# A change to a kernel

A Trainium2 kernel in Tile for eight cores. Each change is traced through the code before it is run; then its result is given, and at the end why.

## The inputs

From the reference program:

~~~python
kernel_name = 'mk_xattn_ffn_d1_seqx_r8_371e19'
~~~

The reference program's inputs, by name, type and shape, before any split over the cores:

~~~text
x: bfloat16 [32, 64, 128]
ctx_1024: bfloat16 [32, 64, 128]
L0_xattn_Wq: bfloat16 [128, 128]
L0_xattn_bq: bfloat16 [128]
L0_xattn_Wk: bfloat16 [128, 128]
L0_xattn_bk: bfloat16 [128]
L0_xattn_Wv: bfloat16 [128, 128]
L0_xattn_bv: bfloat16 [128]
L0_ffn_gate_w: bfloat16 [128, 8]
L0_ffn_gate_b: bfloat16 [8]
L0_ffn_w1: bfloat16 [8, 128, 1024]
L0_ffn_b1: bfloat16 [8, 1024]
L0_ffn_w2: bfloat16 [8, 512, 128]
L0_ffn_b2: bfloat16 [8, 128]
~~~

## The kernel

This version passes the check below.

~~~python
import numpy as np
import ml_dtypes
import concourse.bass as bass
from concourse import mybir
F32 = mybir.dt.float32
BF = mybir.dt.bfloat16
ALU = mybir.AluOpType
ACTF = mybir.ActivationFunctionType
S = 64
D = 128
E = 8
def input_shard_spec():
    return {
        "x": (("core_a", "core_b", "hbm"), None, None),
        "ctx_1024": (("core_a", "core_b", "hbm"), None, None),
    }
def _consts():
    s = np.arange(S)
    lam = s / S
    alpha = float(np.clip(1.0 * (1.0 + 0.5 * (1.5 - 2.0) / 2.0), 0.1, 3.0))
    beta = 2 * 1 + 1 - 2 * 1.5
    wave = 1.0 + 0.1 * np.sin(alpha * lam) * np.cos(-2.0 * lam + beta * lam**2)
    sg = lambda z: 1.0 / (1.0 + np.exp(-z))
    gate = lambda z: 0.9 * 0.5 + 0.1 * sg(z)
    msc = 0.4 * gate(0.7) + 0.3 * gate(0.8) + 0.3 * gate(0.6)
    kidx = s.astype(np.float32) + np.float32(1e-10)
    filt = np.exp(1j * 1.5 * np.arctan(np.log(kidx.astype(np.float64))))
    f3 = filt**3
    f3 = (f3 + np.conj(f3[(-s) % S])) / 2
    th = 2 * np.pi * np.outer(s, s) / S
    tr, ti = np.cos(th), -np.sin(th)
    g = f3[:, None] * np.exp(1j * th) / S
    def blk(a):
        z = np.zeros((2 * S, 2 * S))
        z[:S, :S] = a
        z[S:, S:] = a
        return z
    t = np.concatenate([blk(tr), blk(ti)], 1)
    t_hi = t.astype(ml_dtypes.bfloat16)
    t_lo = (t - t_hi.astype(np.float64)).astype(ml_dtypes.bfloat16)
    gm = np.stack([blk(g.real), blk(g.imag), -blk(g.imag)], 1)
    eye = np.eye(32)
    z = np.zeros((32, 32))
    W, X, Y, Z = [np.concatenate([eye if i == j else z for j in range(4)], 0) for i in range(4)]
    a_re, a_im = (W, -X), (X, W)
    b_re, b_im = (Y, Z), (-Z, Y)
    ap_re, ap_im = (W, X), (-X, W)
    nb_re, nb_im = (-Y, Z), (-Z, -Y)
    left = [a_re, a_im, b_re, b_im, nb_re, nb_im, ap_re, ap_im]
    sl = np.concatenate([np.concatenate([c[0] for c in left], 1), np.concatenate([c[1] for c in left], 1)], 1)
    amat = np.eye(128)
    amat[127, :] = -1.0
    sel8 = np.zeros((8, 8, 128))
    for e in range(8):
        sel8[e, e] = 1.0
    wv = np.tile(wave, 2)[:, None]
    bf = lambda a: np.ascontiguousarray(a).astype(ml_dtypes.bfloat16)
    return dict(
        ca=np.concatenate([t_hi, t_lo, bf(np.eye(128))], 1),
        cb=np.concatenate([bf(sl), bf(amat)], 1),
        cf=np.concatenate([gm.reshape(128, 384), np.eye(128), wv], 1).astype(np.float32),
        sel8=bf(sel8), msc=float(msc),
    )
def kernel(tc, ins, outs):
    nc = tc.nc
    C = _consts()
    msc = C["msc"]
    NU = 3
    x_d, c_d, out_d = ins["x"], ins["ctx_1024"], outs[0]
    with tc.sbuf_pool(name="sb", bufs=1) as sb, tc.tile_pool(name="wk", bufs=3) as wk, \
            tc.psum_pool(name="ps", bufs=1) as ps:
        def bank(shape, name, dt=F32):
            return ps.tile(shape, dt, name=name, tag="bank", bufs=5)
        def wbank(shape, name, dt=F32):
            return ps.tile(shape, dt, name=name, tag="wp", bufs=2)
        def const(name, shape, dt, eng):
            h = nc.inline_tensor(np.ascontiguousarray(C[name]), name="cst_" + name)
            t = sb.tile(shape, dt, name=name)
            eng.dma_start(out=t[:], in_=h.ap() if hasattr(h, "ap") else h[:])
            return t
        xs = sb.tile([128, 2, D], BF, name="xs")
        cs = sb.tile([128, 2, D], BF, name="cs")
        nc.sync.dma_start(out=xs[:], in_=x_d[:, :, :].rearrange("(t b) s d -> (b s) t d", t=2))
        nc.scalar.dma_start(out=cs[:], in_=c_d[:, :, :].rearrange("(t b) s d -> (b s) t d", t=2))
        warm = sb.tile([128, 512], BF, name="warm")
        nc.vector.memset(warm[:], 0.0)
        tiny = sb.tile([128, 1], F32, name="tiny")
        nc.scalar.activation(out=tiny[:], in_=warm[:, 0:1], func=ACTF.Silu)
        ca = const("ca", [128, 640], BF, nc.sync)
        wqkv = sb.tile([128, 3, D], BF, name="wqkv")
        bqkv = sb.tile([128, 3], BF, name="bqkv")
        widx = {"k": 0, "v": 1, "q": 2}
        nc.scalar.dma_start(out=wqkv[:, 0, :], in_=ins["L0_xattn_Wk"][:, :])
        cb = const("cb", [128, 640], BF, nc.sync)
        nc.sync.dma_start(out=wqkv[:, 1, :], in_=ins["L0_xattn_Wv"][:, :])
        nc.sync.dma_start(out=wqkv[:, 2, :], in_=ins["L0_xattn_Wq"][:, :])
        for i, n in enumerate(("k", "v", "q")):
            nc.gpsimd.dma_start(out=bqkv[:, i:i + 1], in_=ins["L0_xattn_b" + n][:].rearrange("(p o) -> p o", o=1))
        cf = const("cf", [128, 513], F32, nc.sync)
        t2 = [ca[:, 0:256], ca[:, 256:512]]
        eyeb = ca[:, 512:640]
        selm, amat = cb[:, 0:512], cb[:, 512:640]
        gmr, gmi, gmn = cf[:, 0:128], cf[:, 128:256], cf[:, 256:384]
        eyef, wave = cf[:, 384:512], cf[:, 512:513]
        w1 = sb.tile([128, E, 1024], BF, name="w1")
        w1p = sb.tile([128, E, 1024], BF, name="w1p")
        w2 = sb.tile([128, E, 4, D], BF, name="w2")
        gwb = sb.tile([128, E], BF, name="gwb")
        gbb = sb.tile([128, E], BF, name="gbb")
        b2b = sb.tile([E, D], BF, name="b2b")
        def load_w1(e, n):
            nc.sync.dma_start(out=w1[:, e:e + n, :], in_=ins["L0_ffn_w1"][e:e + n, :, :].rearrange("e d f -> d e f"))
        def load_w2(e, n):
            nc.sync.dma_start(out=w2[:, e:e + n, :, :], in_=ins["L0_ffn_w2"][e:e + n, :, :].rearrange("e (p c) d -> p e c d", c=4))
        load_w1(0, 1)
        nc.sync.dma_start(out=w1p[127:128, :, :], in_=ins["L0_ffn_b1"][:, :].rearrange("(o e) f -> o e f", o=1))
        load_w1(1, 1)
        load_w2(0, 2)
        nc.sync.dma_start(out=gwb[:], in_=ins["L0_ffn_gate_w"][:, :])
        nc.sync.dma_start(out=gbb[:], in_=ins["L0_ffn_gate_b"][:].rearrange("(o e) -> o e", o=1).broadcast_to([128, E]))
        nc.sync.dma_start(out=b2b[:], in_=ins["L0_ffn_b2"][:, :])
        sel8 = const("sel8", [8, 8, 128], BF, nc.sync)
        for e in (2, 4, 6):
            load_w1(e, 2)
            load_w2(e, 2)
        half = sb.tile([128, 4], F32, name="half")
        nc.gpsimd.memset(half[:], 0.5)
        ones = sb.tile([128, 128], BF, name="ones")
        nc.gpsimd.memset(ones[:], 1.0)
        ytb = sb.tile([128, 256], BF, name="ytb")
        nc.gpsimd.memset(ytb[96:128, :], 1.0)
        bl = sb.tile([128, 3, 128], BF, name="bl")
        nc.gpsimd.memset(bl[:], 0.0)
        pwarm = wbank([128, 512], "pwarm")
        for _ in range(6):
            nc.tensor.matmul(pwarm[:], warm[:, 0:128], warm[:], start=True, stop=True)
        def stats(src, nm, ts, st, mv):
            for t in ts:
                nc.vector.bn_stats(out=st[:, t, :], in_=src[:, t, :])
                nc.vector.bn_aggr(out=mv[:, t, :], in_=st[:, t, :])
        st1 = sb.tile([128, 2, 6], F32, name="st1")
        mv1 = sb.tile([128, 2, 2], F32, name="mv1")
        stats(xs, "1", (0, 1), st1, mv1)
        rn = sb.tile([128, 4], F32, name="rn")
        r1 = sb.tile([128, 4], F32, name="r1")
        nc.vector.tensor_scalar(out=rn[:, 0:2], in0=mv1[:, :, 1], scalar1=1e-5, scalar2=None, op0=ALU.add)
        nc.vector.reciprocal(out=rn[:, 0:2], in_=rn[:, 0:2])
        nc.vector.scalar_tensor_tensor(out=rn[:, 2:4], in0=mv1[:, :, 1], scalar=128.0, in1=rn[:, 0:2], op0=ALU.mult, op1=ALU.mult)
        nc.gpsimd.tensor_tensor(out=r1[:], in0=rn[:], in1=half[:], op=ALU.pow)
        sv = sb.tile([128, 2], F32, name="sv")
        nc.scalar.activation(out=sv[:], in_=r1[:, 2:4], func=ACTF.Tanh, scale=0.5)
        nc.vector.tensor_scalar(out=sv[:], in0=sv[:], scalar1=-1.95, scalar2=-1.95, op0=ALU.mult, op1=ALU.add)
        for _ in range(10):
            nc.vector.scalar_tensor_tensor(out=sv[:], in0=sv[:], scalar=3.9, in1=sv[:], op0=ALU.add, op1=ALU.mult)
        aw = sb.tile([128, 2], F32, name="aw")
        nc.vector.tensor_scalar(out=aw[:], in0=sv[:], scalar1=0.1 / 3.9, scalar2=-0.95, op0=ALU.mult, op1=ALU.add)
        nc.vector.scalar_tensor_tensor(out=aw[:], in0=aw[:], scalar=wave, in1=r1[:, 0:2], op0=ALU.mult, op1=ALU.mult)
        for b in range(2):
            nc.gpsimd.tensor_scalar(out=bl[:, :, 64 * b:64 * b + 1], in0=bqkv[:].rearrange("p (i o) -> p i o", o=1),
                                    scalar1=64.0, scalar2=0.0, op0=ALU.mult, op1=ALU.add)
        t32 = sb.tile([128, 256], F32, name="t32")
        nc.gpsimd.tensor_tensor(out=t32[:], in0=t2[0], in1=t2[1], op=ALU.add)
        pu = bank([128, 2, 256], "puc")
        for t in range(2):
            nc.tensor.matmul(pu[:, t, :], cs[:, t, :], t2[0], start=True, stop=False)
            nc.tensor.matmul(pu[:, t, :], cs[:, t, :], t2[1], start=False, stop=True)
        uc = sb.tile([128, 2, 256], F32, name="uc")
        nc.scalar.mul(out=uc[:, 0], in_=pu[:, 0], mul=msc)
        nc.vector.tensor_scalar(out=uc[:, 1], in0=pu[:, 1], scalar1=msc, scalar2=None, op0=ALU.mult)
        pxt = bank([128, 2, 128], "pxt", BF)
        for t in range(2):
            nc.tensor.transpose(pxt[:, t, :], xs[:, t, :], eyeb)
        xt = sb.tile([128, 2, 128], BF, name="xt")
        nc.scalar.copy(out=xt[:], in_=pxt[:])
        wkv = sb.tile([128, 2, 384], F32, name="wkv")
        pwk = bank([128, 2, 256], "pwk")
        nc.tensor.matmul(pwk[:].rearrange("p r c -> p (r c)"), wqkv[:, 0, :], selm, start=True, stop=True)
        nc.scalar.copy(out=wkv[:, :, 0:256], in_=pwk[:])
        pwv = bank([128, 2, 128], "pwv")
        nc.tensor.matmul(pwv[:], wqkv[:, 1, :], selm.rearrange("p (r c) -> p r c", r=2)[:, :, 0:128], start=True, stop=True)
        nc.scalar.copy(out=wkv[:, :, 256:384], in_=pwv[:])
        wq = sb.tile([128, 512], BF, name="wq")
        pwq = bank([128, 512], "pwq")
        nc.tensor.matmul(pwq[:], wqkv[:, 2, :], selm, start=True, stop=True)
        nc.scalar.copy(out=wq[:], in_=pwq[:])
        pkv, vs, ms = [], [], []
        for t in range(2):
            p = bank([128, 384], "pkv%d" % t)
            for ri in range(2):
                nc.tensor.matmul(p[:], uc[:, t, 128 * ri:128 * ri + 128], wkv[:, ri, :], start=ri == 0, stop=False, skip_group_check=True)
            nc.tensor.matmul(p[:, 0:256], bl[:, 0, :], selm[:, 0:256], start=False, stop=False, skip_group_check=True)
            nc.tensor.matmul(p[:, 256:384], bl[:, 1, :], selm[:, 0:128], start=False, stop=True, skip_group_check=True)
            v = sb.tile([128, 128], F32, name="vs%d" % t)
            nc.scalar.copy(out=v[:], in_=p[:, 256:384])
            pkv.append(p)
            vs.append(v)
        pcs = bank([128, 512], "pcs")
        nc.tensor.matmul(pcs[:], ones[:], wq[:], start=True, stop=True)
        csum = sb.tile([128, 512], F32, name="csum")
        nc.scalar.copy(out=csum[:], in_=pcs[:])
        xw = sb.tile([128, 2, 512], F32, name="xw")
        for t in range(2):
            p = bank([128, 512], "pxw%d" % t)
            nc.tensor.matmul(p[:], xt[:, t, :], wq[:], start=True, stop=True)
            nc.vector.scalar_tensor_tensor(out=xw[:, t, :], in0=csum[:], scalar=mv1[:, t, 0:1], in1=p[:], op0=ALU.mult, op1=ALU.subtract)
        def products(left, right, t, nm):
            pr = wk.tile([128, 2, 2, 128], F32, name="pr" + nm, tag="pr")
            for ri in range(2):
                nc.vector.tensor_tensor(
                    out=pr[:, ri].rearrange("p a (j c) -> p a j c", c=32),
                    in0=left.rearrange("p (a j c) -> p a j c", a=2, c=32),
                    in1=right.rearrange("p (a r c) -> p a r c", a=2, r=2)[:, :, ri, :].unsqueeze(2).broadcast_to([128, 2, 4, 32]),
                    op=ALU.mult)
            sm = wk.tile([128, 2, 2, 2, 32], F32, name="sm" + nm, tag="sm")
            nc.vector.tensor_tensor(out=sm[:].rearrange("p r q i c -> p r (q i c)"), in0=pr[:, :, 0, :], in1=pr[:, :, 1, :], op=ALU.add)
            res = wk.tile([128, 2, 2, 32], F32, name="res" + nm, tag="res" + nm[0])
            nc.vector.tensor_tensor(out=res[:, :, 0, :], in0=sm[:, 0, :, 0, :], in1=sm[:, 1, :, 1, :], op=ALU.subtract)
            nc.vector.tensor_tensor(out=res[:, :, 1, :], in0=sm[:, 0, :, 1, :], in1=sm[:, 1, :, 0, :], op=ALU.add)
            return res
        ts = sb.tile([128, 2, 256], F32, name="ts")
        nc.vector.tensor_scalar(out=ts[:, 0, :], in0=t32[:], scalar1=aw[:, 0:1], scalar2=None, op0=ALU.mult)
        nc.scalar.activation(out=ts[:, 1, :], in_=t32[:], func=ACTF.Copy, scale=aw[:, 1:2])
        for t in range(2):
            ms.append(products(pkv[t][:, 0:256], vs[t][:], t, "m%d" % t))
        def fold(e):
            for j in range(2):
                p = wbank([128, 512], "pfw")
                nc.tensor.matmul(p[:], amat, w1[:, e, 512 * j:512 * j + 512], start=True, stop=True)
                nc.scalar.copy(out=w1p[0:127, e, 512 * j:512 * j + 512], in_=p[0:127, :])
        fold(0)
        x2 = sb.tile([128, 2, D], F32, name="x2")
        st2 = sb.tile([128, 2, 6], F32, name="st2")
        mv2 = sb.tile([128, 2, 2], F32, name="mv2")
        r2 = sb.tile([128, 2], F32, name="r2")
        y = sb.tile([128, 2, D], F32, name="y")
        ytf = sb.tile([128, 256], F32, name="ytf")
        pq = []
        for t in range(2):
            p = bank([128, 256], "pq%d" % t)
            for ri in range(2):
                nc.tensor.matmul(p[:], ts[:, t, 128 * ri:128 * ri + 128], xw[:, t, 256 * ri:256 * ri + 256], start=ri == 0, stop=False)
            nc.tensor.matmul(p[:], bl[:, 2, :], selm[:, 0:256], start=False, stop=True)
            pq.append(p)
        for t in range(2):
            dq = products(pq[t][:], ms[t][:].rearrange("p a r c -> p (a r c)"), t, "d%d" % t)
            pa = bank([128, 128], "patt%d" % t)
            o4 = pa[:].rearrange("p (a i c) -> p a i c", a=2, i=2)
            nc.tensor.matmul(pa[:], gmr, dq[:].rearrange("p a r c -> p (a r c)"), start=True, stop=False, skip_group_check=True)
            nc.tensor.matmul(o4[:, :, 0, :], gmn, dq[:, :, 1, :], start=False, stop=False, skip_group_check=True)
            nc.tensor.matmul(o4[:, :, 1, :], gmi, dq[:, :, 0, :], start=False, stop=True, skip_group_check=True)
            nc.vector.tensor_tensor(out=x2[:, t, 0:96], in0=pa[:, 0:96], in1=xs[:, t, 0:96], op=ALU.add)
            nc.vector.tensor_tensor(out=x2[:, t, 96:128], in0=xs[:, t, 96:128], in1=pa[:, 96:128], op=ALU.subtract)
            stats(x2, "2", (t,), st2, mv2)
            nc.vector.tensor_scalar(out=r2[:, t:t + 1], in0=mv2[:, t, 1:2], scalar1=1e-5, scalar2=None, op0=ALU.add)
            nc.vector.reciprocal(out=r2[:, t:t + 1], in_=r2[:, t:t + 1])
            nc.gpsimd.tensor_tensor(out=r2[:, t:t + 1], in0=r2[:, t:t + 1], in1=half[:, 0:1], op=ALU.pow)
            nc.vector.tensor_scalar(out=y[:, t, :], in0=x2[:, t, :], scalar1=mv2[:, t, 0:1], scalar2=r2[:, t:t + 1],
                                    op0=ALU.subtract, op1=ALU.mult)
            pyt = bank([128, 128], "pyt%d" % t)
            nc.tensor.transpose(pyt[:], y[:, t, :], eyef)
            nc.scalar.copy(out=ytb[0:127, 128 * t:128 * t + 128], in_=pyt[0:127, :])
            nc.vector.tensor_copy(out=ytf[:, 128 * t:128 * t + 128], in_=pyt[:])
        gwf = sb.tile([128, E], F32, name="gwf")
        nc.gpsimd.tensor_copy(out=gwf[:], in_=gwb[:])
        plg = wbank([128, 2, E], "plg")
        for t in range(2):
            nc.tensor.matmul(plg[:, t, :], ytf[:, 128 * t:128 * t + 128], gwf[:], start=True, stop=True)
        lg = sb.tile([128, 2, E], F32, name="lg")
        nc.vector.tensor_tensor(out=lg[:], in0=plg[:], in1=gbb[:].unsqueeze(1).broadcast_to([128, 2, E]), op=ALU.add)
        mx = sb.tile([128, 2, 8], F32, name="mx")
        for t in range(2):
            nc.vector.max(out=mx[:, t, :], in_=lg[:, t, :])
        dl = sb.tile([128, 2], F32, name="dl")
        nc.vector.tensor_tensor(out=dl[:], in0=mx[:, :, 0], in1=mx[:, :, 1], op=ALU.subtract)
        thd = sb.tile([128, 2], F32, name="thd")
        nc.scalar.activation(out=thd[:], in_=dl[:], func=ACTF.Tanh, scale=0.5)
        hs = sb.tile([128, 2, E], F32, name="hs")
        e1 = sb.tile([128, 2, E], F32, name="e1")
        nc.vector.tensor_tensor(out=hs[:], in0=lg[:], in1=mx[:, :, 1:2].broadcast_to([128, 2, E]), op=ALU.is_ge)
        nc.vector.tensor_tensor(out=e1[:], in0=lg[:], in1=mx[:, :, 0:1].broadcast_to([128, 2, E]), op=ALU.is_equal)
        nc.vector.scalar_tensor_tensor(out=e1[:], in0=hs[:], scalar=-0.5, in1=e1[:], op0=ALU.mult, op1=ALU.add)
        nc.vector.tensor_scalar(out=hs[:], in0=hs[:], scalar1=0.5, scalar2=None, op0=ALU.mult)
        G = sb.tile([128, 2, E], F32, name="G")
        pgt = wbank([8, 2, 128], "pgt")
        for t in range(2):
            nc.vector.scalar_tensor_tensor(out=G[:, t, :], in0=e1[:, t, :], scalar=thd[:, t:t + 1], in1=hs[:, t, :], op0=ALU.mult, op1=ALU.add)
            nc.tensor.transpose(pgt[:, t, :], G[:, t, :], eyef)
        gtb = sb.tile([8, 256], BF, name="gtb")
        nc.scalar.copy(out=gtb[:], in_=pgt[:].rearrange("e t s -> e (t s)"))
        gB = sb.tile([128, E, 256], BF, name="gB")
        yG = sb.tile([128, E, 256], BF, name="yG")
        pos = ps.tile([128, 2, 128], F32, name="pos")
        acc = sb.tile([128, 2, D], F32, name="acc")
        mine = sb.tile([128, 2, D], BF, name="mine")
        first = [True]
        acts = {}
        def up(e):
            act = wk.tile([128, 4, 256], BF, name="act", tag="act")
            wv = w1p[:, e, :].rearrange("d (h p c) -> d h p c", h=2, c=4)
            for j in range(2):
                pg = bank([128, 2, 256], "pg")
                for c in range(2):
                    nc.tensor.matmul(pg[:, c, :], wv[:, 1, :, 2 * j + c], ytb[:], start=True, stop=True)
                sg = wk.tile([128, 2, 256], BF, name="sg", tag="sg")
                nc.scalar.activation(out=sg[:], in_=pg[:], func=ACTF.Silu)
                px = bank([128, 2, 256], "px")
                for c in range(2):
                    nc.tensor.matmul(px[:, c, :], wv[:, 0, :, 2 * j + c], ytb[:] if e < NU else yG[:, e, :], start=True, stop=True)
                nc.vector.tensor_tensor(out=act[:, 2 * j:2 * j + 2, :], in0=px[:], in1=sg[:], op=ALU.mult)
            acts[e] = act
        def down(e):
            act = acts[e]
            if e < NU:
                po = wbank([128, 2, 128], "po")
                for t in range(2):
                    for c in range(4):
                        nc.tensor.matmul(po[:, t, :], act[:, c, 128 * t:128 * t + 128], w2[:, e, c, :], start=c == 0, stop=c == 3)
                for t in range(2):
                    src = x2 if e == 0 else acc
                    nc.vector.scalar_tensor_tensor(out=acc[:, t, :], in0=po[:, t, :], scalar=G[:, t, e:e + 1], in1=src[:, t, :],
                                                   op0=ALU.mult, op1=ALU.add)
            else:
                for t in range(2):
                    for c in range(4):
                        nc.tensor.matmul(pos[:, t, :], act[:, c, 128 * t:128 * t + 128], w2[:, e, c, :],
                                         start=False, stop=e == E - 1 and c == 3, skip_group_check=True)
        def spread(e):
            p = wbank([128, 2, 256], "pgb")
            for i in range(2):
                nc.tensor.matmul(p[:, i, :], sel8[:, e + i, :], gtb[:], start=True, stop=True)
            nc.scalar.copy(out=gB[:, e:e + 2, :], in_=p[:])
            for i in range(2):
                nc.gpsimd.tensor_tensor(out=yG[:, e + i, :], in0=ytb[:], in1=gB[:, e + i, :], op=ALU.mult)
        for e in range(1, 4):
            fold(e)
        up(0)
        up(1)
        for e in range(4, 6):
            fold(e)
        for t in range(2):
            nc.tensor.matmul(pos[:, t, :], gtb[:, 128 * t:128 * t + 128], b2b[:], start=t == 0, stop=False, skip_group_check=True)
        spread(3)
        down(0)
        up(2)
        for e in range(6, 8):
            fold(e)
        spread(5)
        down(1)
        up(3)
        spread(6)
        down(2)
        for e in range(4, 8):
            up(e)
            down(e - 1)
        down(7)
        nc.vector.tensor_tensor(out=mine[:], in0=pos[:], in1=acc[:], op=ALU.add)
        every = sb.tile([128, 8, 2, D], BF, name="every")
        with tc.collective(replica_groups=[list(range(8))], shared_outs=[every[:]], sems=1) as cc:
            (recv,) = cc.sems
            cc.remote_dma_broadcast_einops(every[:].rearrange("p r t d -> p r (t d)"), mine[:].rearrange("p t d -> p (t d)"),
                                           remote_sem=recv, repeat="R p f -> S p R f")
            cc.wait_inc(recv, 16, acquire=[every[:]])
        ov = out_d[:, :, :].rearrange("(r t b) s d -> (b s) r t d", r=8, t=2)
        for i, eng in enumerate((nc.sync, nc.scalar)):
            eng.dma_start(out=ov[:, 4 * i:4 * i + 4], in_=every[:, 4 * i:4 * i + 4])
~~~

## The check

Each version is built for the chip and then run in the instruction-level simulator with its race detector on. The run must end, and the outputs must be finite and agree with the reference within bounds. A version can fail by a data race, a semaphore race, a deadlock, NaN or inf, wrong values, a read of memory that it has not written, or a refusal by the build. The simulator fills memory that was never written with NaN and refuses most reads of bytes that still belong to an earlier tile. Tile gives a tile its slot at its first write; tiles of one tag take their slots in the order in which the code first writes them, while other ready work may be reordered; a deadlock over slots is found when the kernel is built. The race detector takes semaphore waits and drains, with what follows from them, as order. Queue order serves between TensorE's matmuls and transposes, except in the row-tile case below; on another engine it does not order a compute instruction's write after an earlier compute instruction's read, whatever the distance. It also counts as data races, when nothing orders them, two engines on one PSUM bank and 32-partition quadrant, reads included; two matmuls from different row tiles of one tiling mode into one bank and quadrant; and two Pool instructions in which different Q7 cores both read or both write the same 16 partitions, the cores being counted from each operand's start partition. A wait on an engine's compute instruction covers its earlier compute instructions. Most reads of SBUF or PSUM bytes last written under another tensor's name are refused, padding included.

## Change 1, to the kernel above

~~~diff
--- before.py
+++ after.py
@@ -50,13 +50,14 @@
     sl = np.concatenate([np.concatenate([c[0] for c in left], 1), np.concatenate([c[1] for c in left], 1)], 1)
     amat = np.eye(128)
     amat[127, :] = -1.0
+    amat[127, 127] = 0.0
     sel8 = np.zeros((8, 8, 128))
     for e in range(8):
         sel8[e, e] = 1.0
     wv = np.tile(wave, 2)[:, None]
     bf = lambda a: np.ascontiguousarray(a).astype(ml_dtypes.bfloat16)
     return dict(
-        ca=np.concatenate([t_hi, t_lo, bf(np.eye(128))], 1),
+        ca=np.concatenate([t_hi, t_lo], 1),
         cb=np.concatenate([bf(sl), bf(amat)], 1),
         cf=np.concatenate([gm.reshape(128, 384), np.eye(128), wv], 1).astype(np.float32),
         sel8=bf(sel8), msc=float(msc),
@@ -65,7 +66,7 @@
     nc = tc.nc
     C = _consts()
     msc = C["msc"]
-    NU = 3
+    NU = 4
     x_d, c_d, out_d = ins["x"], ins["ctx_1024"], outs[0]
     with tc.sbuf_pool(name="sb", bufs=1) as sb, tc.tile_pool(name="wk", bufs=3) as wk, \
             tc.psum_pool(name="ps", bufs=1) as ps:
@@ -86,11 +87,10 @@
         nc.vector.memset(warm[:], 0.0)
         tiny = sb.tile([128, 1], F32, name="tiny")
         nc.scalar.activation(out=tiny[:], in_=warm[:, 0:1], func=ACTF.Silu)
-        ca = const("ca", [128, 640], BF, nc.sync)
+        ca = const("ca", [128, 512], BF, nc.sync)
         wqkv = sb.tile([128, 3, D], BF, name="wqkv")
         bqkv = sb.tile([128, 3], BF, name="bqkv")
-        widx = {"k": 0, "v": 1, "q": 2}
-        nc.scalar.dma_start(out=wqkv[:, 0, :], in_=ins["L0_xattn_Wk"][:, :])
+        nc.sync.dma_start(out=wqkv[:, 0, :], in_=ins["L0_xattn_Wk"][:, :])
         cb = const("cb", [128, 640], BF, nc.sync)
         nc.sync.dma_start(out=wqkv[:, 1, :], in_=ins["L0_xattn_Wv"][:, :])
         nc.sync.dma_start(out=wqkv[:, 2, :], in_=ins["L0_xattn_Wq"][:, :])
@@ -98,7 +98,6 @@
             nc.gpsimd.dma_start(out=bqkv[:, i:i + 1], in_=ins["L0_xattn_b" + n][:].rearrange("(p o) -> p o", o=1))
         cf = const("cf", [128, 513], F32, nc.sync)
         t2 = [ca[:, 0:256], ca[:, 256:512]]
-        eyeb = ca[:, 512:640]
         selm, amat = cb[:, 0:512], cb[:, 512:640]
         gmr, gmi, gmn = cf[:, 0:128], cf[:, 128:256], cf[:, 256:384]
         eyef, wave = cf[:, 384:512], cf[:, 512:513]
@@ -106,55 +105,65 @@
         w1p = sb.tile([128, E, 1024], BF, name="w1p")
         w2 = sb.tile([128, E, 4, D], BF, name="w2")
         gwb = sb.tile([128, E], BF, name="gwb")
-        gbb = sb.tile([128, E], BF, name="gbb")
+        gbb = sb.tile([1, E], BF, name="gbb")
         b2b = sb.tile([E, D], BF, name="b2b")
         def load_w1(e, n):
             nc.sync.dma_start(out=w1[:, e:e + n, :], in_=ins["L0_ffn_w1"][e:e + n, :, :].rearrange("e d f -> d e f"))
         def load_w2(e, n):
             nc.sync.dma_start(out=w2[:, e:e + n, :, :], in_=ins["L0_ffn_w2"][e:e + n, :, :].rearrange("e (p c) d -> p e c d", c=4))
         load_w1(0, 1)
+        nc.sync.dma_start(out=gwb[:], in_=ins["L0_ffn_gate_w"][:, :])
+        nc.sync.dma_start(out=gbb[:], in_=ins["L0_ffn_gate_b"][:].rearrange("(o e) -> o e", o=1))
+        load_w1(1, 1)
         nc.sync.dma_start(out=w1p[127:128, :, :], in_=ins["L0_ffn_b1"][:, :].rearrange("(o e) f -> o e f", o=1))
-        load_w1(1, 1)
-        load_w2(0, 2)
-        nc.sync.dma_start(out=gwb[:], in_=ins["L0_ffn_gate_w"][:, :])
-        nc.sync.dma_start(out=gbb[:], in_=ins["L0_ffn_gate_b"][:].rearrange("(o e) -> o e", o=1).broadcast_to([128, E]))
-        nc.sync.dma_start(out=b2b[:], in_=ins["L0_ffn_b2"][:, :])
-        sel8 = const("sel8", [8, 8, 128], BF, nc.sync)
         for e in (2, 4, 6):
             load_w1(e, 2)
-            load_w2(e, 2)
-        half = sb.tile([128, 4], F32, name="half")
-        nc.gpsimd.memset(half[:], 0.5)
-        ones = sb.tile([128, 128], BF, name="ones")
-        nc.gpsimd.memset(ones[:], 1.0)
-        ytb = sb.tile([128, 256], BF, name="ytb")
-        nc.gpsimd.memset(ytb[96:128, :], 1.0)
+        sel8 = const("sel8", [8, 8, 128], BF, nc.sync)
+        nc.sync.dma_start(out=b2b[:], in_=ins["L0_ffn_b2"][:, :])
+        load_w2(0, 4)
+        load_w2(4, 4)
+        half = sb.tile([128, 2], F32, name="half")
+        nc.vector.memset(half[:], 0.5)
+        last = sb.tile([1, 128], BF, name="last")
+        nc.vector.memset(last[:], 0.0)
+        nc.vector.memset(last[:, 127:128], 1.0)
         bl = sb.tile([128, 3, 128], BF, name="bl")
-        nc.gpsimd.memset(bl[:], 0.0)
+        nc.vector.memset(bl[:], 0.0)
+        ytb = sb.tile([128, 2, 128], BF, name="ytb")
+        nc.vector.memset(ytb[96:128], 1.0)
+        ytf = sb.tile([128, 2, 128], F32, name="ytf")
+        nc.vector.memset(ytf[96:128], 1.0)
         pwarm = wbank([128, 512], "pwarm")
-        for _ in range(6):
-            nc.tensor.matmul(pwarm[:], warm[:, 0:128], warm[:], start=True, stop=True)
-        def stats(src, nm, ts, st, mv):
+        def heat(n, cols=512):
+            for _ in range(n):
+                nc.tensor.matmul(pwarm[:, 0:cols], warm[:, 0:128], warm[:, 0:cols], start=True, stop=True)
+        heat(6)
+        def stats(src, ts, st, mv):
             for t in ts:
                 nc.vector.bn_stats(out=st[:, t, :], in_=src[:, t, :])
                 nc.vector.bn_aggr(out=mv[:, t, :], in_=st[:, t, :])
         st1 = sb.tile([128, 2, 6], F32, name="st1")
         mv1 = sb.tile([128, 2, 2], F32, name="mv1")
-        stats(xs, "1", (0, 1), st1, mv1)
-        rn = sb.tile([128, 4], F32, name="rn")
-        r1 = sb.tile([128, 4], F32, name="r1")
-        nc.vector.tensor_scalar(out=rn[:, 0:2], in0=mv1[:, :, 1], scalar1=1e-5, scalar2=None, op0=ALU.add)
-        nc.vector.reciprocal(out=rn[:, 0:2], in_=rn[:, 0:2])
-        nc.vector.scalar_tensor_tensor(out=rn[:, 2:4], in0=mv1[:, :, 1], scalar=128.0, in1=rn[:, 0:2], op0=ALU.mult, op1=ALU.mult)
-        nc.gpsimd.tensor_tensor(out=r1[:], in0=rn[:], in1=half[:], op=ALU.pow)
+        stats(xs, (0, 1), st1, mv1)
+        nrm = sb.tile([128, 2], F32, name="nrm")
+        r1 = sb.tile([128, 2], F32, name="r1")
+        nc.vector.tensor_scalar(out=nrm[:], in0=mv1[:, :, 1], scalar1=1e-5, scalar2=None, op0=ALU.add)
+        nc.vector.reciprocal(out=nrm[:], in_=nrm[:])
+        nc.vector.scalar_tensor_tensor(out=nrm[:], in0=mv1[:, :, 1], scalar=128.0, in1=nrm[:], op0=ALU.mult, op1=ALU.mult)
+        nc.gpsimd.tensor_tensor(out=nrm[:], in0=nrm[:], in1=half[:], op=ALU.pow)
         sv = sb.tile([128, 2], F32, name="sv")
-        nc.scalar.activation(out=sv[:], in_=r1[:, 2:4], func=ACTF.Tanh, scale=0.5)
+        nc.scalar.activation(out=sv[:], in_=nrm[:], func=ACTF.Tanh, scale=0.5)
+        nc.gpsimd.tensor_scalar(out=r1[:], in0=mv1[:, :, 1], scalar1=1e-5, scalar2=-0.5, op0=ALU.add, op1=ALU.pow)
         nc.vector.tensor_scalar(out=sv[:], in0=sv[:], scalar1=-1.95, scalar2=-1.95, op0=ALU.mult, op1=ALU.add)
         for _ in range(10):
             nc.vector.scalar_tensor_tensor(out=sv[:], in0=sv[:], scalar=3.9, in1=sv[:], op0=ALU.add, op1=ALU.mult)
         aw = sb.tile([128, 2], F32, name="aw")
-        nc.vector.tensor_scalar(out=aw[:], in0=sv[:], scalar1=0.1 / 3.9, scalar2=-0.95, op0=ALU.mult, op1=ALU.add)
-        nc.vector.scalar_tensor_tensor(out=aw[:], in0=aw[:], scalar=wave, in1=r1[:, 0:2], op0=ALU.mult, op1=ALU.mult)
+        nc.vector.tensor_scalar(out=aw[:], in0=sv[:], scalar1=-0.1 / 3.9, scalar2=0.95, op0=ALU.mult, op1=ALU.add)
+        nc.vector.scalar_tensor_tensor(out=aw[:], in0=aw[:], scalar=wave, in1=r1[:], op0=ALU.mult, op1=ALU.mult)
+        xq = sb.tile([128, 2, D], F32, name="xq")
+        for t in range(2):
+            nc.vector.tensor_scalar(out=xq[:, t, :], in0=xs[:, t, :], scalar1=mv1[:, t, 0:1], scalar2=aw[:, t:t + 1],
+                                    op0=ALU.subtract, op1=ALU.mult)
         for b in range(2):
             nc.gpsimd.tensor_scalar(out=bl[:, :, 64 * b:64 * b + 1], in0=bqkv[:].rearrange("p (i o) -> p i o", o=1),
                                     scalar1=64.0, scalar2=0.0, op0=ALU.mult, op1=ALU.add)
@@ -166,12 +175,6 @@
             nc.tensor.matmul(pu[:, t, :], cs[:, t, :], t2[1], start=False, stop=True)
         uc = sb.tile([128, 2, 256], F32, name="uc")
         nc.scalar.mul(out=uc[:, 0], in_=pu[:, 0], mul=msc)
-        nc.vector.tensor_scalar(out=uc[:, 1], in0=pu[:, 1], scalar1=msc, scalar2=None, op0=ALU.mult)
-        pxt = bank([128, 2, 128], "pxt", BF)
-        for t in range(2):
-            nc.tensor.transpose(pxt[:, t, :], xs[:, t, :], eyeb)
-        xt = sb.tile([128, 2, 128], BF, name="xt")
-        nc.scalar.copy(out=xt[:], in_=pxt[:])
         wkv = sb.tile([128, 2, 384], F32, name="wkv")
         pwk = bank([128, 2, 256], "pwk")
         nc.tensor.matmul(pwk[:].rearrange("p r c -> p (r c)"), wqkv[:, 0, :], selm, start=True, stop=True)
@@ -179,31 +182,24 @@
         pwv = bank([128, 2, 128], "pwv")
         nc.tensor.matmul(pwv[:], wqkv[:, 1, :], selm.rearrange("p (r c) -> p r c", r=2)[:, :, 0:128], start=True, stop=True)
         nc.scalar.copy(out=wkv[:, :, 256:384], in_=pwv[:])
-        wq = sb.tile([128, 512], BF, name="wq")
+        nc.vector.tensor_scalar(out=uc[:, 1], in0=pu[:, 1], scalar1=msc, scalar2=None, op0=ALU.mult)
+        wq = sb.tile([128, 2, 256], F32, name="wq")
         pwq = bank([128, 512], "pwq")
         nc.tensor.matmul(pwq[:], wqkv[:, 2, :], selm, start=True, stop=True)
-        nc.scalar.copy(out=wq[:], in_=pwq[:])
         pkv, vs, ms = [], [], []
         for t in range(2):
             p = bank([128, 384], "pkv%d" % t)
+            nc.tensor.matmul(p[:, 0:256], bl[:, 0, :], selm[:, 0:256], start=True, stop=False, skip_group_check=True)
+            nc.tensor.matmul(p[:, 256:384], bl[:, 1, :], selm[:, 0:128], start=False, stop=False, skip_group_check=True)
             for ri in range(2):
-                nc.tensor.matmul(p[:], uc[:, t, 128 * ri:128 * ri + 128], wkv[:, ri, :], start=ri == 0, stop=False, skip_group_check=True)
-            nc.tensor.matmul(p[:, 0:256], bl[:, 0, :], selm[:, 0:256], start=False, stop=False, skip_group_check=True)
-            nc.tensor.matmul(p[:, 256:384], bl[:, 1, :], selm[:, 0:128], start=False, stop=True, skip_group_check=True)
+                nc.tensor.matmul(p[:], uc[:, t, 128 * ri:128 * ri + 128], wkv[:, ri, :], start=False, stop=ri == 1, skip_group_check=True)
             v = sb.tile([128, 128], F32, name="vs%d" % t)
             nc.scalar.copy(out=v[:], in_=p[:, 256:384])
+            if t == 0:
+                nc.scalar.copy(out=wq[:].rearrange("p r c -> p (r c)"), in_=pwq[:])
             pkv.append(p)
             vs.append(v)
-        pcs = bank([128, 512], "pcs")
-        nc.tensor.matmul(pcs[:], ones[:], wq[:], start=True, stop=True)
-        csum = sb.tile([128, 512], F32, name="csum")
-        nc.scalar.copy(out=csum[:], in_=pcs[:])
-        xw = sb.tile([128, 2, 512], F32, name="xw")
-        for t in range(2):
-            p = bank([128, 512], "pxw%d" % t)
-            nc.tensor.matmul(p[:], xt[:, t, :], wq[:], start=True, stop=True)
-            nc.vector.scalar_tensor_tensor(out=xw[:, t, :], in0=csum[:], scalar=mv1[:, t, 0:1], in1=p[:], op0=ALU.mult, op1=ALU.subtract)
-        def products(left, right, t, nm):
+        def products(left, right, t, nm, eng):
             pr = wk.tile([128, 2, 2, 128], F32, name="pr" + nm, tag="pr")
             for ri in range(2):
                 nc.vector.tensor_tensor(
@@ -212,154 +208,161 @@
                     in1=right.rearrange("p (a r c) -> p a r c", a=2, r=2)[:, :, ri, :].unsqueeze(2).broadcast_to([128, 2, 4, 32]),
                     op=ALU.mult)
             sm = wk.tile([128, 2, 2, 2, 32], F32, name="sm" + nm, tag="sm")
-            nc.vector.tensor_tensor(out=sm[:].rearrange("p r q i c -> p r (q i c)"), in0=pr[:, :, 0, :], in1=pr[:, :, 1, :], op=ALU.add)
+            eng.tensor_tensor(out=sm[:].rearrange("p r q i c -> p r (q i c)"), in0=pr[:, :, 0, :], in1=pr[:, :, 1, :], op=ALU.add)
             res = wk.tile([128, 2, 2, 32], F32, name="res" + nm, tag="res" + nm[0])
-            nc.vector.tensor_tensor(out=res[:, :, 0, :], in0=sm[:, 0, :, 0, :], in1=sm[:, 1, :, 1, :], op=ALU.subtract)
-            nc.vector.tensor_tensor(out=res[:, :, 1, :], in0=sm[:, 0, :, 1, :], in1=sm[:, 1, :, 0, :], op=ALU.add)
+            eng.tensor_tensor(out=res[:, :, 0, :], in0=sm[:, 0, :, 0, :], in1=sm[:, 1, :, 1, :], op=ALU.subtract)
+            eng.tensor_tensor(out=res[:, :, 1, :], in0=sm[:, 0, :, 1, :], in1=sm[:, 1, :, 0, :], op=ALU.add)
             return res
-        ts = sb.tile([128, 2, 256], F32, name="ts")
-        nc.vector.tensor_scalar(out=ts[:, 0, :], in0=t32[:], scalar1=aw[:, 0:1], scalar2=None, op0=ALU.mult)
-        nc.scalar.activation(out=ts[:, 1, :], in_=t32[:], func=ACTF.Copy, scale=aw[:, 1:2])
-        for t in range(2):
-            ms.append(products(pkv[t][:, 0:256], vs[t][:], t, "m%d" % t))
         def fold(e):
             for j in range(2):
                 p = wbank([128, 512], "pfw")
                 nc.tensor.matmul(p[:], amat, w1[:, e, 512 * j:512 * j + 512], start=True, stop=True)
                 nc.scalar.copy(out=w1p[0:127, e, 512 * j:512 * j + 512], in_=p[0:127, :])
-        fold(0)
+        ux = sb.tile([128, 2, 256], F32, name="ux")
+        pux = bank([128, 2, 256], "pux")
+        for t in range(2):
+            nc.tensor.matmul(pux[:, t, :], xq[:, t, :], t32[:], start=True, stop=True)
+        nc.scalar.copy(out=ux[:, 0, :], in_=pux[:, 0, :])
+        ms.append(products(pkv[0][:, 0:256], vs[0][:], 0, "m0", nc.vector))
+        nc.scalar.copy(out=ux[:, 1, :], in_=pux[:, 1, :])
+        pq = []
+        for t in range(2):
+            p = bank([128, 256], "pq%d" % t)
+            nc.tensor.matmul(p[:], bl[:, 2, :], selm[:, 0:256], start=True, stop=False)
+            for ri in range(2):
+                nc.tensor.matmul(p[:], ux[:, t, 128 * ri:128 * ri + 128], wq[:, ri, :], start=False, stop=ri == 1)
+            pq.append(p)
+        ms.append(products(pkv[1][:, 0:256], vs[1][:], 1, "m1", nc.gpsimd))
+        for e in range(3):
+            fold(e)
         x2 = sb.tile([128, 2, D], F32, name="x2")
         st2 = sb.tile([128, 2, 6], F32, name="st2")
         mv2 = sb.tile([128, 2, 2], F32, name="mv2")
         r2 = sb.tile([128, 2], F32, name="r2")
         y = sb.tile([128, 2, D], F32, name="y")
-        ytf = sb.tile([128, 256], F32, name="ytf")
-        pq = []
-        for t in range(2):
-            p = bank([128, 256], "pq%d" % t)
-            for ri in range(2):
-                nc.tensor.matmul(p[:], ts[:, t, 128 * ri:128 * ri + 128], xw[:, t, 256 * ri:256 * ri + 256], start=ri == 0, stop=False)
-            nc.tensor.matmul(p[:], bl[:, 2, :], selm[:, 0:256], start=False, stop=True)
-            pq.append(p)
-        for t in range(2):
-            dq = products(pq[t][:], ms[t][:].rearrange("p a r c -> p (a r c)"), t, "d%d" % t)
+        gwf = sb.tile([128, E], F32, name="gwf")
+        mx = sb.tile([128, 2, 8], F32, name="mx")
+        dl = sb.tile([128, 2], F32, name="dl")
+        thd = sb.tile([128, 2], F32, name="thd")
+        hs = sb.tile([128, 2, E], F32, name="hs")
+        e1 = sb.tile([128, 2, E], F32, name="e1")
+        G = sb.tile([128, 2, E], F32, name="G")
+        gtb = sb.tile([8, 2, 128], BF, name="gtb")
+        gB = sb.tile([128, 2, E, 128], BF, name="gB")
+        yG = sb.tile([128, 2, E, 128], BF, name="yG")
+        pgw = wbank([128, E], "pgw")
+        nc.tensor.matmul(pgw[:], amat, gwb[:], start=True, stop=False)
+        nc.tensor.matmul(pgw[:], last[:], gbb[:], start=False, stop=True)
+        nc.scalar.copy(out=gwf[:], in_=pgw[:])
+        def finish_attention(t):
+            dq = products(pq[t][:], ms[t][:].rearrange("p a r c -> p (a r c)"), t, "d%d" % t, nc.vector)
             pa = bank([128, 128], "patt%d" % t)
             o4 = pa[:].rearrange("p (a i c) -> p a i c", a=2, i=2)
             nc.tensor.matmul(pa[:], gmr, dq[:].rearrange("p a r c -> p (a r c)"), start=True, stop=False, skip_group_check=True)
             nc.tensor.matmul(o4[:, :, 0, :], gmn, dq[:, :, 1, :], start=False, stop=False, skip_group_check=True)
             nc.tensor.matmul(o4[:, :, 1, :], gmi, dq[:, :, 0, :], start=False, stop=True, skip_group_check=True)
+            return pa
+        def norm2(t, pa):
             nc.vector.tensor_tensor(out=x2[:, t, 0:96], in0=pa[:, 0:96], in1=xs[:, t, 0:96], op=ALU.add)
             nc.vector.tensor_tensor(out=x2[:, t, 96:128], in0=xs[:, t, 96:128], in1=pa[:, 96:128], op=ALU.subtract)
-            stats(x2, "2", (t,), st2, mv2)
-            nc.vector.tensor_scalar(out=r2[:, t:t + 1], in0=mv2[:, t, 1:2], scalar1=1e-5, scalar2=None, op0=ALU.add)
-            nc.vector.reciprocal(out=r2[:, t:t + 1], in_=r2[:, t:t + 1])
-            nc.gpsimd.tensor_tensor(out=r2[:, t:t + 1], in0=r2[:, t:t + 1], in1=half[:, 0:1], op=ALU.pow)
+            stats(x2, (t,), st2, mv2)
+            nc.gpsimd.tensor_scalar(out=r2[:, t:t + 1], in0=mv2[:, t, 1:2], scalar1=1e-5, scalar2=-0.5, op0=ALU.add, op1=ALU.pow)
             nc.vector.tensor_scalar(out=y[:, t, :], in0=x2[:, t, :], scalar1=mv2[:, t, 0:1], scalar2=r2[:, t:t + 1],
                                     op0=ALU.subtract, op1=ALU.mult)
             pyt = bank([128, 128], "pyt%d" % t)
             nc.tensor.transpose(pyt[:], y[:, t, :], eyef)
-            nc.scalar.copy(out=ytb[0:127, 128 * t:128 * t + 128], in_=pyt[0:127, :])
-            nc.vector.tensor_copy(out=ytf[:, 128 * t:128 * t + 128], in_=pyt[:])
-        gwf = sb.tile([128, E], F32, name="gwf")
-        nc.gpsimd.tensor_copy(out=gwf[:], in_=gwb[:])
-        plg = wbank([128, 2, E], "plg")
-        for t in range(2):
-            nc.tensor.matmul(plg[:, t, :], ytf[:, 128 * t:128 * t + 128], gwf[:], start=True, stop=True)
-        lg = sb.tile([128, 2, E], F32, name="lg")
-        nc.vector.tensor_tensor(out=lg[:], in0=plg[:], in1=gbb[:].unsqueeze(1).broadcast_to([128, 2, E]), op=ALU.add)
-        mx = sb.tile([128, 2, 8], F32, name="mx")
-        for t in range(2):
-            nc.vector.max(out=mx[:, t, :], in_=lg[:, t, :])
-        dl = sb.tile([128, 2], F32, name="dl")
-        nc.vector.tensor_tensor(out=dl[:], in0=mx[:, :, 0], in1=mx[:, :, 1], op=ALU.subtract)
-        thd = sb.tile([128, 2], F32, name="thd")
-        nc.scalar.activation(out=thd[:], in_=dl[:], func=ACTF.Tanh, scale=0.5)
-        hs = sb.tile([128, 2, E], F32, name="hs")
-        e1 = sb.tile([128, 2, E], F32, name="e1")
-        nc.vector.tensor_tensor(out=hs[:], in0=lg[:], in1=mx[:, :, 1:2].broadcast_to([128, 2, E]), op=ALU.is_ge)
-        nc.vector.tensor_tensor(out=e1[:], in0=lg[:], in1=mx[:, :, 0:1].broadcast_to([128, 2, E]), op=ALU.is_equal)
-        nc.vector.scalar_tensor_tensor(out=e1[:], in0=hs[:], scalar=-0.5, in1=e1[:], op0=ALU.mult, op1=ALU.add)
-        nc.vector.tensor_scalar(out=hs[:], in0=hs[:], scalar1=0.5, scalar2=None, op0=ALU.mult)
-        G = sb.tile([128, 2, E], F32, name="G")
-        pgt = wbank([8, 2, 128], "pgt")
-        for t in range(2):
+            nc.scalar.copy(out=ytb[0:127, t, :], in_=pyt[0:127, :])
+            nc.vector.tensor_copy(out=ytf[0:127, t, :], in_=pyt[0:127, :])
+        def gate(t):
+            plg = wbank([128, E], "plg")
+            nc.tensor.matmul(plg[:], ytf[:, t, :], gwf[:], start=True, stop=True)
+            nc.vector.max(out=mx[:, t, :], in_=plg[:])
+            nc.vector.tensor_tensor(out=dl[:, t:t + 1], in0=mx[:, t, 0:1], in1=mx[:, t, 1:2], op=ALU.subtract)
+            nc.scalar.activation(out=thd[:, t:t + 1], in_=dl[:, t:t + 1], func=ACTF.Tanh, scale=0.5)
+            nc.vector.tensor_scalar(out=hs[:, t, :], in0=plg[:], scalar1=mx[:, t, 1:2], scalar2=0.5, op0=ALU.is_ge, op1=ALU.mult)
+            nc.vector.scalar_tensor_tensor(out=e1[:, t, :], in0=plg[:], scalar=mx[:, t, 0:1], in1=hs[:, t, :], op0=ALU.is_equal, op1=ALU.subtract)
             nc.vector.scalar_tensor_tensor(out=G[:, t, :], in0=e1[:, t, :], scalar=thd[:, t:t + 1], in1=hs[:, t, :], op0=ALU.mult, op1=ALU.add)
-            nc.tensor.transpose(pgt[:, t, :], G[:, t, :], eyef)
-        gtb = sb.tile([8, 256], BF, name="gtb")
-        nc.scalar.copy(out=gtb[:], in_=pgt[:].rearrange("e t s -> e (t s)"))
-        gB = sb.tile([128, E, 256], BF, name="gB")
-        yG = sb.tile([128, E, 256], BF, name="yG")
+            pgt = wbank([8, 128], "pgt")
+            nc.tensor.transpose(pgt[:], G[:, t, :], eyef)
+            nc.scalar.copy(out=gtb[:, t, :], in_=pgt[:])
+        def spread(t, e0):
+            p = wbank([128, 4, 128], "pgb")
+            for i in range(4):
+                nc.tensor.matmul(p[:, i, :], sel8[:, e0 + i, :], gtb[:, t, :], start=True, stop=True)
+            nc.scalar.copy(out=gB[:, t, e0:e0 + 4, :], in_=p[:])
+            for i in range(4):
+                nc.gpsimd.tensor_tensor(out=yG[:, t, e0 + i, :], in0=ytb[:, t, :], in1=gB[:, t, e0 + i, :], op=ALU.mult)
         pos = ps.tile([128, 2, 128], F32, name="pos")
-        acc = sb.tile([128, 2, D], F32, name="acc")
-        mine = sb.tile([128, 2, D], BF, name="mine")
-        first = [True]
+        acc = sb.tile([128, D], F32, name="acc")
+        mine = [sb.tile([128, D], BF, name="mine%d" % t) for t in range(2)]
         acts = {}
-        def up(e):
-            act = wk.tile([128, 4, 256], BF, name="act", tag="act")
+        def up(t, e):
+            scaled = t == 1 or e >= NU
+            act = wk.tile([128, 4, 128], BF, name="act", tag="act")
             wv = w1p[:, e, :].rearrange("d (h p c) -> d h p c", h=2, c=4)
-            for j in range(2):
-                pg = bank([128, 2, 256], "pg")
-                for c in range(2):
-                    nc.tensor.matmul(pg[:, c, :], wv[:, 1, :, 2 * j + c], ytb[:], start=True, stop=True)
-                sg = wk.tile([128, 2, 256], BF, name="sg", tag="sg")
-                nc.scalar.activation(out=sg[:], in_=pg[:], func=ACTF.Silu)
-                px = bank([128, 2, 256], "px")
-                for c in range(2):
-                    nc.tensor.matmul(px[:, c, :], wv[:, 0, :, 2 * j + c], ytb[:] if e < NU else yG[:, e, :], start=True, stop=True)
-                nc.vector.tensor_tensor(out=act[:, 2 * j:2 * j + 2, :], in0=px[:], in1=sg[:], op=ALU.mult)
-            acts[e] = act
-        def down(e):
-            act = acts[e]
-            if e < NU:
-                po = wbank([128, 2, 128], "po")
-                for t in range(2):
-                    for c in range(4):
-                        nc.tensor.matmul(po[:, t, :], act[:, c, 128 * t:128 * t + 128], w2[:, e, c, :], start=c == 0, stop=c == 3)
-                for t in range(2):
-                    src = x2 if e == 0 else acc
-                    nc.vector.scalar_tensor_tensor(out=acc[:, t, :], in0=po[:, t, :], scalar=G[:, t, e:e + 1], in1=src[:, t, :],
-                                                   op0=ALU.mult, op1=ALU.add)
+            pg = bank([128, 4, 128], "pg")
+            for c in range(4):
+                nc.tensor.matmul(pg[:, c, :], wv[:, 1, :, c], ytb[:, t, :], start=True, stop=True)
+            sg = wk.tile([128, 4, 128], BF, name="sg", tag="sg")
+            nc.scalar.activation(out=sg[:], in_=pg[:], func=ACTF.Silu)
+            px = bank([128, 4, 128], "px")
+            for c in range(4):
+                nc.tensor.matmul(px[:, c, :], wv[:, 0, :, c], yG[:, t, e, :] if scaled else ytb[:, t, :], start=True, stop=True)
+            nc.vector.tensor_tensor(out=act[:], in0=px[:], in1=sg[:], op=ALU.mult)
+            acts[t, e] = act
+        def down(t, e):
+            act = acts[t, e]
+            if t == 0 and e < NU:
+                po = wbank([128, 128], "po")
+                for c in range(4):
+                    nc.tensor.matmul(po[:], act[:, c, :], w2[:, e, c, :], start=c == 0, stop=c == 3)
+                src = x2[:, 0, :] if e == 0 else acc[:]
+                nc.vector.scalar_tensor_tensor(out=acc[:], in0=po[:], scalar=G[:, 0, e:e + 1], in1=src, op0=ALU.mult, op1=ALU.add)
             else:
-                for t in range(2):
-                    for c in range(4):
-                        nc.tensor.matmul(pos[:, t, :], act[:, c, 128 * t:128 * t + 128], w2[:, e, c, :],
-                                         start=False, stop=e == E - 1 and c == 3, skip_group_check=True)
-        def spread(e):
-            p = wbank([128, 2, 256], "pgb")
-            for i in range(2):
-                nc.tensor.matmul(p[:, i, :], sel8[:, e + i, :], gtb[:], start=True, stop=True)
-            nc.scalar.copy(out=gB[:, e:e + 2, :], in_=p[:])
-            for i in range(2):
-                nc.gpsimd.tensor_tensor(out=yG[:, e + i, :], in0=ytb[:], in1=gB[:, e + i, :], op=ALU.mult)
-        for e in range(1, 4):
-            fold(e)
-        up(0)
-        up(1)
-        for e in range(4, 6):
-            fold(e)
-        for t in range(2):
-            nc.tensor.matmul(pos[:, t, :], gtb[:, 128 * t:128 * t + 128], b2b[:], start=t == 0, stop=False, skip_group_check=True)
-        spread(3)
-        down(0)
-        up(2)
-        for e in range(6, 8):
-            fold(e)
-        spread(5)
-        down(1)
-        up(3)
-        spread(6)
-        down(2)
-        for e in range(4, 8):
-            up(e)
-            down(e - 1)
-        down(7)
-        nc.vector.tensor_tensor(out=mine[:], in0=pos[:], in1=acc[:], op=ALU.add)
-        every = sb.tile([128, 8, 2, D], BF, name="every")
-        with tc.collective(replica_groups=[list(range(8))], shared_outs=[every[:]], sems=1) as cc:
-            (recv,) = cc.sems
-            cc.remote_dma_broadcast_einops(every[:].rearrange("p r t d -> p r (t d)"), mine[:].rearrange("p t d -> p (t d)"),
-                                           remote_sem=recv, repeat="R p f -> S p R f")
-            cc.wait_inc(recv, 16, acquire=[every[:]])
-        ov = out_d[:, :, :].rearrange("(r t b) s d -> (b s) r t d", r=8, t=2)
-        for i, eng in enumerate((nc.sync, nc.scalar)):
-            eng.dma_start(out=ov[:, 4 * i:4 * i + 4], in_=every[:, 4 * i:4 * i + 4])
+                for c in range(4):
+                    nc.tensor.matmul(pos[:, t, :], act[:, c, :], w2[:, e, c, :], start=False, stop=e == E - 1 and c == 3,
+                                     skip_group_check=True)
+        def b2term(t):
+            nc.tensor.matmul(pos[:, t, :], gtb[:, t, :], b2b[:], start=t == 0, stop=False, skip_group_check=True)
+        every = [sb.tile([128, 8, D], BF, name="every%d" % t) for t in range(2)]
+        ov = out_d[:, :, :].rearrange("(r t b) s d -> (b s) t r d", r=8, t=2)
+        def send(t):
+            nc.vector.tensor_tensor(out=mine[t][:], in0=pos[:, t, :], in1=acc[:] if t == 0 else x2[:, 1, :], op=ALU.add)
+            with tc.collective(replica_groups=[list(range(8))], shared_outs=[every[t][:]], sems=1) as cc:
+                (recv,) = cc.sems
+                cc.remote_dma_broadcast_einops(every[t][:], mine[t][:], remote_sem=recv, repeat="R p f -> S p R f")
+                cc.wait_inc(recv, 16, acquire=[every[t][:]])
+            nc.sync.dma_start(out=ov[:, t], in_=every[t][:])
+        pa0 = finish_attention(0)
+        pa1 = finish_attention(1)
+        norm2(0, pa0)
+        fold(3)
+        gate(0)
+        norm2(1, pa1)
+        up(0, 0)
+        up(0, 1)
+        fold(4)
+        spread(0, 4)
+        b2term(0)
+        down(0, 0)
+        gate(1)
+        up(0, 2)
+        fold(5)
+        down(0, 1)
+        up(0, 3)
+        fold(6)
+        down(0, 2)
+        spread(1, 0)
+        fold(7)
+        spread(1, 4)
+        b2term(1)
+        order = [(0, e) for e in range(4, 8)] + [(1, e) for e in range(8)]
+        prev = (0, 3)
+        for u in order:
+            up(*u)
+            down(*prev)
+            if prev == (0, 7):
+                send(0)
+            prev = u
+        down(*prev)
+        send(1)
~~~

### Trace

1. Hunks in order.
 - `_consts`: `amat[127,127]` becomes 0; `ca` shrinks to 512 columns; `NU` is 4.
 - DMAs: Wk moves to the sync queue, `gbb` becomes [1, E], and the weight loads are reordered.
 - Setup: memsets move to VectorE, `ones` goes, `last` is new, `ytf` gets a memset, and `half` is [128, 2].
 - Norm 1: `r1` comes from a Pool `add, pow`; the sign of `aw` flips; `xq` is new.
 - Projections: `xt`, `csum` and `xw` go; `wq` is F32; the `pkv` bias matmuls move first.
 - `products` gains an engine argument; `ux`/`pux` replace `ts`.
 - Gate, FFN and output are split per `t`: `gate(t)`, `spread(t,e0)`, `up(t,e)`, `down(t,e)` and two collectives.

2. Removed names: do any uses survive? `eyeb` served only the `pxt` block, `ones` only `pcs`, and `xt` and `csum` only `xw`; all those blocks are removed. `widx` had no use. Both `stats` calls match the new four arguments. Nothing dangles.

3. `amat` and the gate. `matmul(pgw, amat, gwb)` gives w[m] − w[127] for m < 127, and 0 at m = 127 now that `amat[127,127] = 0.0`. `last` is 1 only at column 127, so the second matmul adds the gate bias to row 127 alone. `ytf[96:128]` is set to 1.0, then `ytf[0:127, t, :]` is copied, so row 127 stays 1. y sums to zero over d, so the logits equal y·w + b. `fold` copies only `p[0:127]`, so the new zero does not reach the expert weights.

4. The second `pgw` matmul has K = 1 and the first K = 128, both beginning at partition 0. Could they conflict as row tiles? The stated race needs different row tiles of one tiling mode; a whole-array matmul and one at row position 0 are not two such tiles. `pos` in the passing code likewise takes K = 8 and then K = 128 into one bank. The first matmul carries start, so the second accumulates.

5. Query algebra. Formerly `xw` was mean·csum − x·wq, times a negative `aw` inside `ts`. Now `aw` uses `-0.1 / 3.9` and `0.95`, and `xq` = (x − mean)·aw. The two signs cancelled before and both are absent now. `pux[:, t]` = xqᵀ·t32 has shape [d, 256]; `pq` contracts d against `wq[:, ri, :]`, columns 256·ri, as before. The bias matmul opens with start. Shapes and values hold.

6. Norm 1: `nrm` = (128·var/(var+eps))^0.5, formerly `r1[:, 2:4]`. `r1` = (var+eps)^−0.5, as before. Is Pool `tensor_scalar` with pow legal? Operands are SBUF F32 and immediates; Pool already ran pow through `tensor_tensor`. The Trainium skill does not say more about pow; nothing printed forbids it.

7. `pkv` written bits: the first bias matmul, columns 0:256, carries start and clears the whole 2 KiB bank's bits. The second, columns 256:384, finds clear bits and overwrites; the `uc` matmuls then add over all 384 columns. The Trainium skill's PSUM page states this bank-wide clear. No stale sum results.

8. Engine legality in `products`: for m1 the multiplies that read PSUM `pkv[1]` remain `nc.vector`; only the SBUF adds use Pool. Pool operands all start at partition 0 with 128 partitions, so the core mapping is the same in each.

9. `bank` slots, 5, taken in the order of first writes: puc, pwk, pwv, pwq, pkv0, pkv1, pux, pq0, pq1, patt0, patt1, pyt0, pyt1, pg, px.
 - pkv1 needs both `uc` reads, which precede it.
 - pq1 needs the `wq` copy, done in trip t == 0.
 - patt0 needs m0 and vs0; patt1 needs m1; pyt1 needs d0; the first pg needs d1, and `finish_attention(1)` precedes it.
 - The next px needs `norm2(0)`, and the pg of `up(0, 1)` needs `norm2(1)`.
 
 Every release precedes its successor in code, so there is no cycle.

10. `wp` slots, 2: pwarm, six pfw, pgw, two pfw, plg, pgt, two pfw, pgb, po, plg, pgt and so on. pgt takes the slot beside plg; plg's readers (`max`, `hs`, `e1`) are emitted before it and need no third slot. Each pfw, pgb and po is read directly after writing. Total banks are 5 + 2 + 1 = 8, as before. No deadlock.

11. `act`, bufs 3: (0,0), (0,1), then down(0,0), (0,2), then down(0,1), (0,3), then down(0,2), (0,4), then down(0,3). At most three are live. The loop keeps two live.

12. Gate arithmetic: `hs` = 0.5·(l ≥ second); `e1` = (l == first) − hs; G = e1·th + hs. The top gives 0.5 + 0.5·th, the second 0.5 − 0.5·th, the rest 0. It equals the old form. `mx` is taken from the same F32 `plg`, so the equality is exact. Only one tensor input is in PSUM.

13. `yG` coverage: `spread(0, 4)` writes t = 0, experts 4..7; `spread(1, 0)` and `spread(1, 4)` write t = 1, 0..7. `up` reads `yG` when `t == 1 or e >= NU`, exactly that set. `sel8` tops out at index 7. `pgb` is 4·128·4 = 2048 bytes, one bank.

14. `pos`: `b2term(0)` carries start; `b2term(1)` does not and finds clear bits in columns 128:256. Down for t = 0 runs e = 4..7; t = 1 runs 0..7. `send(0)` reads `pos[:, 0, :]` on VectorE while later matmuls write `pos[:, 1, :]` in the same bank and quadrants: a collision? It is one tile, and Tile serializes accesses of two engines to one bank within a tensor, so the later `down(1, 0)` waits for the read. That read also follows `down(0, 7)`. A read between matmuls of other columns leaves the bits alone.

15. Residuals: `acc` begins from `x2[:, 0, :]` at e = 0 and takes experts 0..3; `send(0)` adds it. `send(1)` adds `x2[:, 1, :]`, whose experts are all in `pos`. No term is doubled or lost.

16. Two collectives: each has its own `mine%d`, `every%d` and `sems=1` handle, and waits for 16 with `acquire`, as the passing code does once. Names differ, so tiles do not share. Core order is the same on all eight, so no cross wait arises. How the builder allocates the second semaphore is not printed. The output DMA reads `every[t]` after the wait; `ov[:, t]` is [128, 8, 128], matching.

17. Loads: `load_w2(0, 4)` and `(4, 4)` cover all experts; w1 pieces cover 0, 1, 2–3, 4–5, 6–7. `ytb` row 127 stays 1.0 because copies stop at 127.

18. Forecast: no fault was found on the printed lines. The riskiest new access is `send(0)` reading `pos` between TensorE writes, closed by Tile's same-bank serialization; the residual doubt is the second collective's semaphore and Pool pow. The version is expected to pass.

Verdict before the run: it passes the check (chance of passing: 77 in 100).

### Result

The version was refused by the build.

~~~text
AssertionError: tensor_scalar on nc.gpsimd: op0=add and op1=pow must each be one of bypass, add, subtract, mult, max, min, is_equal, is_gt, is_ge, is_le, is_lt, the Pool engine's TENSOR_SCALAR op set (neuron-cc: NCC_IXCG966 "Instruction engine check failed (Pool)"; a bit-vector op pair is a Vector-engine-only form there, NCC_IBIR766). not_equal and the bit-vector ops run on nc.vector.tensor_scalar; divide, pow, mod and abs_max on neither engine's tensor_scalar
~~~

## Trying a fix

The message says that `tensor_scalar` on `nc.gpsimd` got `op0=add` and `op1=pow`, and that `pow` is in neither engine's `tensor_scalar` set. Step 6 wrongly inferred legality from Pool's `tensor_tensor` pow. The change's `r1` line has exactly this pair, and its `r2` line in `norm2` repeats it, so both must go; moving them to `nc.vector` would be refused too. A repair must supply (var + 1e-5)^-0.5 for each. Since 1/(var + 1e-5) raised to `half` is that value, VectorE's add and `reciprocal` followed by Pool `tensor_tensor` pow suffice, forms which the passing kernel builds. For norm 1 the sum and reciprocal go into `r1`, where the still needed reciprocal survives the product written to `nrm`; the Pool pow then replaces it in place.

~~~diff
--- before.py
+++ after.py
@@ -148,11 +148,11 @@
         nrm = sb.tile([128, 2], F32, name="nrm")
         r1 = sb.tile([128, 2], F32, name="r1")
-        nc.vector.tensor_scalar(out=nrm[:], in0=mv1[:, :, 1], scalar1=1e-5, scalar2=None, op0=ALU.add)
-        nc.vector.reciprocal(out=nrm[:], in_=nrm[:])
-        nc.vector.scalar_tensor_tensor(out=nrm[:], in0=mv1[:, :, 1], scalar=128.0, in1=nrm[:], op0=ALU.mult, op1=ALU.mult)
+        nc.vector.tensor_scalar(out=r1[:], in0=mv1[:, :, 1], scalar1=1e-5, scalar2=None, op0=ALU.add)
+        nc.vector.reciprocal(out=r1[:], in_=r1[:])
+        nc.vector.scalar_tensor_tensor(out=nrm[:], in0=mv1[:, :, 1], scalar=128.0, in1=r1[:], op0=ALU.mult, op1=ALU.mult)
         nc.gpsimd.tensor_tensor(out=nrm[:], in0=nrm[:], in1=half[:], op=ALU.pow)
         sv = sb.tile([128, 2], F32, name="sv")
         nc.scalar.activation(out=sv[:], in_=nrm[:], func=ACTF.Tanh, scale=0.5)
-        nc.gpsimd.tensor_scalar(out=r1[:], in0=mv1[:, :, 1], scalar1=1e-5, scalar2=-0.5, op0=ALU.add, op1=ALU.pow)
+        nc.gpsimd.tensor_tensor(out=r1[:], in0=r1[:], in1=half[:], op=ALU.pow)
         nc.vector.tensor_scalar(out=sv[:], in0=sv[:], scalar1=-1.95, scalar2=-1.95, op0=ALU.mult, op1=ALU.add)
         for _ in range(10):
@@ -267,5 +267,7 @@
             nc.vector.tensor_tensor(out=x2[:, t, 96:128], in0=xs[:, t, 96:128], in1=pa[:, 96:128], op=ALU.subtract)
             stats(x2, (t,), st2, mv2)
-            nc.gpsimd.tensor_scalar(out=r2[:, t:t + 1], in0=mv2[:, t, 1:2], scalar1=1e-5, scalar2=-0.5, op0=ALU.add, op1=ALU.pow)
+            nc.vector.tensor_scalar(out=r2[:, t:t + 1], in0=mv2[:, t, 1:2], scalar1=1e-5, scalar2=None, op0=ALU.add)
+            nc.vector.reciprocal(out=r2[:, t:t + 1], in_=r2[:, t:t + 1])
+            nc.gpsimd.tensor_tensor(out=r2[:, t:t + 1], in0=r2[:, t:t + 1], in1=half[:, 0:1], op=ALU.pow)
             nc.vector.tensor_scalar(out=y[:, t, :], in0=x2[:, t, :], scalar1=mv2[:, t, 0:1], scalar2=r2[:, t:t + 1],
                                     op0=ALU.subtract, op1=ALU.mult)
~~~

No `tensor_scalar` with pow remains, and each replacement form stood in the passing kernel. `half` is [128, 2], enough for `r1` and its first column for `r2`; no tile or PSUM slot is added. The extra accesses of `r1` are dependencies that Tile tracks. The refusal came early in the build, so a later fault may still be hidden, chiefly in the two collectives or the split feed-forward part. That is the main weight against a pass. Chance of passing: 77 in 100.

The patched version passed the check.

The run shows that with both Pool calls rewritten nothing else in the change fails the check. That both had to be rewritten follows from the op set in the message; neither rewrite was run alone, and the patched version was not run on a chip. The patch cures the fault for the check. It gives up the fused add and power on Pool for `r1` and for `r2`. For `r2` the add and the reciprocal go back to VectorE; for `r1` the patch reuses the sum and reciprocal that the change already computed there for `nrm`. No other printed line has this form.

## Why change 1 failed

An op is legal only in the instruction whose own op set holds it. The rule for `tensor_scalar` comes from the build's message. Before the change the lines were protected because add and reciprocal ran on VectorE and the power was a Pool `tensor_tensor` against the tile `half`. The message does not name the line; the `r1` call comes first in the code, so it is likely the one that raised the assertion.

On a chip. The build refuses this version, so no program exists and nothing reaches a chip.

The trace in hindsight. Step 6 went wrong. It asked "Is Pool `tensor_scalar` with pow legal?" and closed on "Pool already ran pow through `tensor_tensor`" and "nothing printed forbids it". That took the absence of a printed rule for permission. The printed code gave a hint: the passing kernel kept the add and the power in separate instructions and filled `half` only to use pow as a `tensor_tensor`; its Pool `tensor_scalar` used just `mult` and `add`. The op list itself is not printed before the result and had to be known.

The same form in `norm2` was visited by no step; step 8, headed engine legality, covered only `products`. Step 18 named Pool pow as residual doubt but still forecast a pass. The second collective's semaphore, its other doubt, raised no fault in the patched version.

To carry over. When a change fuses steps into a Pool `tensor_scalar`, check `op0` and `op1` each against that instruction's own op set; `pow` working in Pool `tensor_tensor` does not make it legal there.
